# A change to a kernel

A Trainium2 kernel in raw Bass. Each change is traced through the code before it is run; then its result is given, and at the end why.

## The inputs

From the reference program:

~~~python
kernel_name = 'mk_decoder_postln_d1_seqx_r4_838ca9'
~~~

The reference program's inputs, by name, type and shape:

~~~text
x: float32 [2, 512, 1024]
ctx_4096: float32 [2, 1024, 1024]
L0_attn_in_proj_w: float32 [1024, 4096]
L0_attn_conv_w: float32 [2048, 4]
L0_attn_conv_b: float32 [2048]
L0_attn_x_proj_w: float32 [96, 2048]
L0_attn_dt_proj_w: float32 [2048, 64]
L0_attn_dt_bias: float32 [2048]
L0_attn_A_log: float32 [2048, 16]
L0_attn_D_param: float32 [2048]
L0_attn_out_proj_w: float32 [1024, 2048]
L0_attn_dt_ln_w: float32 [64]
L0_attn_B_ln_w: float32 [16]
L0_attn_C_ln_w: float32 [16]
L0_xattn_Wq: float32 [1536, 1024]
L0_xattn_Wk: float32 [384, 1024]
L0_xattn_Wv: float32 [384, 1024]
L0_xattn_Wo: float32 [1024, 1536]
L0_ffn_w1: float32 [3584, 1024]
L0_ffn_w1_scale: float32 [28, 8]
L0_ffn_w3: float32 [3584, 1024]
L0_ffn_w3_scale: float32 [28, 8]
L0_ffn_w2: float32 [1024, 3584]
L0_ffn_w2_scale: float32 [8, 28]
~~~

## The kernel

This version passes the check below. Parts that the changes do not touch are left out, as marked.

~~~python
from contextlib import ExitStack
import numpy as np
import concourse.bass as bass
from concourse import mybir
F32 = mybir.dt.float32
F32R = mybir.dt.float32r
ALU = mybir.AluOpType
ACT = mybir.ActivationFunctionType
AX_X = mybir.AxisListType.X
P = 128
B, L, H = 2, 512, 1024
TOK = B * L
HT = H // P
DIN, NS, R, KC = 2048, 16, 64, 4
IT = DIN // P
E = R + 2 * NS
CTX = 1024
NH, KV, HD = 16, 4, 96
G = NH // KV
S = CTX + L
ST = S // P
# ... lines 22 to 28 left out
TOP = 229344
class Phase:
    def __init__(self, nc):
        self.nc, self.banks, self.sems = nc, ExitStack(), []
    def bank(self, name, shape):
        return self.banks.enter_context(self.nc.psum_tensor(name, shape, F32))
    def sem(self, name):
        self.sems.append(self.nc.alloc_semaphore(name))
        return self.sems[-1]
# ... lines 38 to 43 left out
    def __init__(self, nc, phase, at=BASE):
        self.nc, self.phase, self.at = nc, phase, at
# ... lines 46 to 60 left out
def mamba_in(nc, res, d, xc):
    sb = Arena(nc, "in")
    def sem(n):
        return res.sem("in_" + n)
# ... lines 65 to 101 left out
    par_ld, bc_st = sem("par_ld"), sem("bc_st")
    x_hi_done, x_lo_done = sem("x_hi_done"), sem("x_lo_done")
    w_hi_done, w_lo_done = sem("w_hi_done"), sem("w_lo_done")
    init_done, zeroed = sem("init_done"), sem("zeroed")
# ... lines 106 to 120 left out
    with nc.Block() as block:
# ... lines 122 to 190 left out
        def _(act):
# ... lines 192 to 207 left out
            with act.Fori(0, IT // 2) as j:
                for s in range(2):
# ... lines 210 to 213 left out
                    nc.scalar.activation(xz[s][:, :, KC - 1:], ps[s][:], ACT.Copy).then_inc(left, 1)
                    act.wait_ge(conv_step, 4 * m + 4)
                    nc.scalar.activation(xc4[:, :, m, :], pre[s][:], ACT.Silu).then_inc(xc_done, 1)
                    act.wait_ge(zeroed, 5)
                    act.wait_ge(xproj_done, m)
                    act.wait_ge(xc_done, m + 1)
                    nc.scalar.activation(xc_hi[s][:], xc4[:, :, m, :], ACT.Copy).then_inc(xc_hi_done, 1)
# ... lines 221 to 223 left out
            nc.scalar.activation(ssm, ps_xp, ACT.Copy).then_inc(ssm_done, 1)
# ... lines 225 to 229 left out
            def exponentials(i):
# ... lines 231 to 236 left out
                for s in range(2):
                    act.wait_ge(part_done, 2 * (i + s) + 2)
                    nc.scalar.activation(ee[s][:], ee[s][:], ACT.Exp, scale=-1.0).then_inc(e_done, 1)
# ... lines 240 to 258 left out
        def _(dve):
# ... lines 260 to 265 left out
            nc.vector.memset(zero[:].bitcast(F32), 0.0).then_inc(zeroed, 1)
            nc.vector.memset(xpw_hi[1][:].bitcast(F32), 0.0).then_inc(zeroed, 1)
            nc.vector.memset(xpw_lo[1][:].bitcast(F32), 0.0).then_inc(zeroed, 1)
            nc.vector.memset(xc_hi[1][:].bitcast(F32), 0.0).then_inc(zeroed, 1)
            nc.vector.memset(xc_lo[1][:].bitcast(F32), 0.0).then_inc(zeroed, 1)
# ... lines 271 to 274 left out
            dve.wait_ge(par_ld, 16 * 8)
            with dve.Fori(0, IT // 2) as j:
                for s in range(2):
# ... lines 278 to 285 left out
                    nc.vector.tensor_scalar(acc[s][:], xz[s][:, :, 0:L], cw[:, m, 0:1], cb[:, bass.ds(m, 1)],
                                            ALU.mult, ALU.add).then_inc(conv_step, 1)
                    for t in range(1, KC):
                        a, o = (acc, pre) if t % 2 else (pre, acc)
                        dve.wait_ge(conv_step, 4 * m + t)
                        nc.vector.scalar_tensor_tensor(o[s][:], xz[s][:, :, t:t + L], cw[:, m, t:t + 1], a[s][:],
                                                       ALU.mult, ALU.add).then_inc(conv_step, 1)
# ... lines 293 to 301 left out
            nc.vector.scalar_tensor_tensor(ssm_n, ssm, lnw[:, 0:1], sq, ALU.mult, ALU.mult).then_inc(n_done, 1)
            def softplus(i):
                for s in range(2):
# ... lines 305 to 307 left out
                    nc.vector.tensor_scalar(dd[s][:], ee[s][:], 1.0, -1.0, ALU.add, ALU.add).then_inc(one_done, 1)
# ... lines 309 to 311 left out
                for s in range(2):
                    dve.wait_ge(l_done, i + s + 1)
                    dve.wait_ge(rest_done, i + s + 1)
                    nc.vector.tensor_tensor(dd[s][:], dd[s][:], ll[s][:], ALU.add).then_inc(ln_done, 1)
                for s in range(2):
                    dve.wait_ge(ln_done, i + s + 1)
                    nc.vector.tensor_tensor(dd[s][:], dd[s][:], rl[s][:], ALU.add).then_inc(dt_done, 1)
            with dve.Fori(IT // 2 + 1, IT - 1) as j:
# ... lines 320 to 327 left out
            for s in range(2):
                dve.wait_ge(dt_done, IT - 1 + s)
                dve.wait_ge(u_st[s], 16 * (IT // 2 - 1))
                nc.vector.tensor_tensor(uu[s][:], dd[s][:], xc4[:, :, IT - 2 + s, :], ALU.mult).then_inc(u_done, 1)
        @block.gpsimd
        def _(pool):
            pool.wait_ge(par_ld, 16 * 8)
            pool.wait_ge(zeroed, 5)
            with pool.Fori(0, IT // 2) as j:
# ... lines 337 to 340 left out
            with pool.Fori(0, IT // 2 - 1) as j:
                for s in range(2):
                    pool.wait_ge(dt_done, 2 * j + s + 1)
                    pool.wait_ge(u_st[s], 16 * j)
                    nc.gpsimd.tensor_tensor(uu[s][:], dd[s][:], xc4[:, :, 2 * j + s, :], ALU.mult).then_inc(u_done, 1)
        @block.tensor
        def _(pe):
            def main(m, s):
                pe.wait_ge(w_lo_done, m + 1)
                pe.wait_ge(left, m)
                for k in range(HT):
                    pe.wait_ge(x_lo_done, k + 1)
                    for b in range(B):
                        c = slice(b * L, (b + 1) * L)
# ... lines 355 to 364 left out
            pe.wait_ge(zeroed, 5)
# ... lines 366 to 368 left out
            with pe.Fori(0, IT // 2) as j:
# ... lines 370 to 376 left out
            pe.wait_ge(par_ld, 16 * 8)
# ... lines 378 to 388 left out
            with pe.Fori(IT // 2 + 1, IT - 1) as j:
# ... lines 390 to 395 left out
def mamba_scan(nc, res, d, xc):
    sb = Arena(nc, "scan")
    def sem(n):
        return res.sem("scan_" + n)
    NIT = B * IT
    CG = 4
# ... lines 402 to 474 stand in the diff
            def load_spread(tile, src, done):
                for a in range(CG):
                    sp.dma_start(tile[a * CW:(a + 1) * CW], src.rearrange("(c d) l -> d c l", c=CG)).then_inc(done, 16)
            def load_rows(tile, b, row, done):
# ... lines 479 to 655 stand in the diff
            return res.sem(f"{phase}_ln_{n}")
        self.nc, self.v, self.summed = nc, v, summed
        self.mean_w, self.eps = mean_w, eps
        self.sq = sq
# ... lines 660 to 678 left out
    def add(self, dve, m):
        dve.wait_ge(self.set, 2)
        dve.wait_ge(self.total_done, m)
        self.nc.vector.tensor_tensor(self.total[:], self.total[:], self.tile(m), ALU.add).then_inc(self.total_done, 1)
# ... lines 683 to 688 left out
    def center(self, dve):
        for m in range(HT):
            self.center_tile(dve, m)
            if self.summed and m:
                self.add_square(dve, m - 1)
        if self.summed:
# ... lines 695 to 698 left out
    def add_square(self, dve, m):
# ... lines 700 to 702 left out
        self.nc.vector.tensor_tensor(self.sq_total[:], self.sq_total[:], self.sq[m % 2][:], ALU.add).then_inc(self.sq_used, 1)
    def variance(self, pe):
        if self.summed:
# ... lines 706 to 729 left out
    def scale(self, dve):
# ... lines 731 to 735 left out
        for m in range(self.by_vector):
            self.nc.vector.tensor_tensor(self.tile(m), self.tile(m), self.rstd[:], ALU.mult).then_inc(self.out_done, 1)
    def pool(self, pool):
        pool.wait_ge(self.rstd_done, 1)
        pool.wait_ge(self.c_done, HT)
        for m in range(self.by_vector, HT):
            self.nc.gpsimd.tensor_tensor(self.tile(m), self.tile(m), self.rstd[:], ALU.mult).then_inc(self.out_pool, 1)
    def wait_tile(self, eng, m):
        if m < self.by_vector:
            eng.wait_ge(self.out_done, m + 1)
        else:
            eng.wait_ge(self.out_pool, m - self.by_vector + 1)
# ... lines 748 to 753 left out
def project_norm_qkv(nc, res, d):
    sb = Arena(nc, "mid")
    def sem(n):
        return res.sem("mid_" + n)
    KT = IT
    NSTEP = B * KT
    KW = KV * HD
    KF = KW // P
    QF = NH * HD // P
    NCH = B * S // L
# ... lines 764 to 767 left out
    kb = [sb(f"kb{s}", [P, L]) for s in range(2)]
# ... lines 769 to 792 left out
    ps_k, ps_v, ps_q = ps[:, 0:2], ps[:, 2:4], ps[:, 4:8].rearrange("p (s b) l -> p s b l", s=2)
# ... lines 794 to 804 left out
    k_st = [sem(f"k_st{s}") for s in range(2)]
# ... lines 806 to 810 left out
    kv_hi_done, kv_lo_done = sem("kv_hi_done"), sem("kv_lo_done")
    wq_hi_done, wq_lo_done = sem("wq_hi_done"), sem("wq_lo_done")
    h_hi_done, h_lo_done = sem("h_hi_done"), sem("h_lo_done")
    k_mm, v_mm, kb_done, vb_done = sem("k_mm"), sem("v_mm"), sem("kb_done"), sem("vb_done")
# ... lines 815 to 817 left out
        for i, (first, last) in enumerate(((0, 3), (3, 5), (5, KT // 2 - 1))):
# ... lines 819 to 836 left out
    with nc.Block() as block:
# ... lines 838 to 886 left out
        def _(act):
# ... lines 888 to 935 left out
            def query(m, s):
                act.wait_ge(q_mm, m + 1)
                act.wait_ge(q_st[s], 16 * (m // 2))
                nc.scalar.activation(qb[s][:], ps_q[:, s], ACT.Copy).then_inc(qb_done, 1)
            for free in (kb_done, vb_done, qb_done):
                act.sem_inc(free, 2)
# ... lines 942 to 960 left out
        def _(dve):
# ... lines 962 to 966 left out
            def split_w(b):
                dve.wait_ge(kv_hi_done, b + 1)
# ... lines 969 to 974 left out
            def add(b):
                dve.wait_ge(used, KT * (b + 1) + 1)
                dve.wait_ge(v_ld, 16 * HT)
                for m in (range(HT), (2, 3, 0, 1, *range(4, HT)))[b]:
                    c = v[:, m, b * L:(b + 1) * L]
                    nc.vector.tensor_tensor(c, c, ps[:, m], ALU.add).then_inc(v_done, 1)
# ... lines 981 to 1007 left out
        def _(pool):
            with pool.Fori(0, NSTEP // 2) as j:
                for s in range(2):
                    pool.wait_ge(a_ld[s], 32 * (j + 1))
                    nc.gpsimd.tensor_tensor(a[s][:], a[s][:], gate[s][:], ALU.mult).then_inc(gated, 1)
        @block.tensor
        def _(pe):
# ... lines 1015 to 1022 left out
            def keys(q):
                s = q % 2
                pe.wait_ge(h_lo_done, q + 1)
                for i in range(KF):
                    n = KF * (q - B * CC) + i
                    pe.wait_ge(kb_done, n + 1)
# ... lines 1029 to 1032 left out
                    last.then_inc(k_mm, 1)
# ... lines 1034 to 1043 left out
            pe.sem_inc(used, 1)
            for b in range(B):
                step(KT * b, 0, start=True)
                step(KT * b + 1, 1)
                with pe.Fori(KT // 2 * b + 1, KT // 2 * (b + 1) - 1) as j:
# ... lines 1049 to 1064 left out
            for q in range(3, NCH):
# ... lines 1066 to 1070 left out
            with pe.Fori(0, QF // 2) as j:
# ... lines 1072 to 1079 left out
def attention(nc, res, d):
    sb = Arena(nc, "at")
    def sem(n):
        return res.sem("at_" + n)
# ... lines 1084 to 1086 left out
    NSL = 6
# ... lines 1088 to 1091 left out
    v = sb("v", [P, ST, HD])
# ... lines 1093 to 1095 left out
    v_hi = [sb(f"v_hi{s}", [P, ST, P], F32R) for s in range(2)]
    v_lo = [sb(f"v_lo{s}", [P, ST, P], F32R) for s in range(2)]
    q_hi = [sb(f"q_hi{s}", [HD + 1, L], F32R) for s in range(NQ)]
    q_lo = [sb(f"q_lo{s}", [HD, L], F32R) for s in range(NQ)]
    p = [sb(f"p{s}", [P, L]) for s in range(NSL)]
    p_hi = [sb(f"p_hi{s}", [P, L], F32R) for s in range(NSL)]
    p_lo = [sb(f"p_lo{s}", [P, L], F32R) for s in range(NSL)]
    neg_max = sb("neg_max", [P, QT, HD + 1], F32R)
    ident = sb("ident", [P, P])
# ... lines 1105 to 1107 left out
    NB = S // L
    ps_mx = res.bank("at_ps_mx", [P, NB, L])
    ps_s = [res.bank(f"at_ps_s{s}", [P, L]) for s in range(2)]
    ps_o = [res.bank(f"at_ps_o{s}", [P, L]) for s in range(2)]
    ps_t = res.bank("at_ps_t", [HD + 1, L])
# ... lines 1113 to 1116 left out
    kv_hi_done, kv_lo_done = sem("kv_hi_done"), sem("kv_lo_done")
    q_hi_done, q_lo_done = sem("q_hi_done"), sem("q_lo_done")
    mx_mm, max_done, t_mm, row_done = sem("mx_mm"), sem("max_done"), sem("t_mm"), sem("row_done")
    s_mm, p_hi_done, pv_mm = sem("s_mm"), sem("p_hi_done"), sem("pv_mm")
    exp_done = sem("exp_done")
    p_lo_done = sem("p_lo_done")
    rs_done, on_done = sem("rs_done"), sem("on_done")
    def heads(eng, body):
        with eng.Fori(0, NW // 2) as j:
            for s in range(2):
# ... lines 1127 to 1132 stand in the diff
            def load_kv(w):
                sp.dma_start(k[:], d["k"].rearrange("b (g e) s -> (b g) e s", g=KV)[w]).then_inc(kv_ld, 16)
                sp.dma_start(v[:], d["v"].rearrange("b g p t d -> (b g) p t d")[w]).then_inc(kv_ld, 16)
            def load_q(hd, s):
                sp.dma_start(q[s][:], d["q"].rearrange("b (h e) l -> (b h) e l", h=NH)[hd % NHD]).then_inc(q_ld[s], 16)
            def store(hd, s):
                sp.wait_ge(on_done, 3 * hd + 3)
                sp.dma_start(d["attn"][hd], on[s][:]).then_inc(on_st[s], 16)
            def body(hd, w, g, s):
                if g == 0:
                    sp.wait_ge(kv_lo_done, 2 * w + 2)
                    load_kv((w + 1) % NW)
                sp.wait_ge(q_lo_done, hd + 2)
                load_q(hd + 3, 1 - g % 2)
                store(hd, g % 2)
# ... lines 1148 to 1150 left out
            sp.dma_start(ident[:], d["ident"]).then_inc(id_ld, 16)
            sp.wait_ge(q_lo_done, 1)
            load_q(2, 0)
            heads(sp, body)
            store(NHD, 0)
# ... lines 1156 to 1161 left out
        def _(act):
            def split_kv(w, s, part):
                act.wait_ge(kv_ld, 32 * (w + 1))
                if part < 3:
                    c = slice(part * L, (part + 1) * L)
                    nc.scalar.activation(k_hi[s][0:HD, c], k[:, c], ACT.Copy).then_inc(kv_hi_done, 1)
                else:
                    c = slice((part - 3) * ST // 3, (part - 2) * ST // 3)
                    nc.scalar.activation(v_hi[s][:, c, 0:HD], v[:, c], ACT.Copy).then_inc(kv_hi_done, 1)
            def queries(hd, s):
                act.wait_ge(q_ld[s % 2], 16 * (hd // 2 + 1))
                nc.scalar.activation(q_hi[s][0:HD], q[s % 2][:], ACT.Copy).then_inc(q_hi_done, 1)
            def row(hd, s):
                act.wait_ge(t_mm, hd + 1)
                nc.scalar.activation(q_hi[s][HD:HD + 1], ps_t[HD:HD + 1], ACT.Copy).then_inc(row_done, 1)
            def body(hd, w, g, s):
                for t in range(ST):
                    n = ST * hd + t
                    act.wait_ge(s_mm, n + 1)
                    act.wait_ge(p_lo_done, n + 1)
                    nc.scalar.activation(p[t % NSL][:], ps_s[t % 2][:], ACT.Exp, scale=SCALE).then_inc(exp_done, 1)
                    act.wait_ge(exp_done, n + 3)
                    act.wait_ge(pv_mm, n + 1)
# ... lines 1185 to 1193 stand in the diff
            queries(0, 0)
            for part in range(6):
                split_kv(0, 0, part)
            queries(1, 1)
            act.wait_ge(id_ld, 16)
            nc.scalar.activation(ident_r[:], ident[:], ACT.Copy).then_inc(id_done, 1)
            row(0, 0)
            act.wait_ge(before_done, 1)
            heads(act, body)
# ... lines 1203 to 1209 stand in the diff
                nc.vector.tensor_tensor(v_lo[s][:, :, 0:HD], v[:], f32(v_hi[s][:, :, 0:HD]),
                                        ALU.subtract).then_inc(kv_lo_done, 1)
            def queries(hd, s):
                dve.wait_ge(q_hi_done, hd + 1)
# ... lines 1214 to 1219 left out
            def reciprocals(hd, e):
                dve.wait_ge(pv_mm, NSL + ST * hd)
                dve.wait_ge(on_done, 3 * hd)
                nc.vector.reciprocal(rs[HD:P], ps_o[1 - e][HD:P]).then_inc(rs_done, 1)
            def divide(hd, e):
                dve.wait_ge(rs_done, hd + 1)
                dve.wait_ge(on_st[e], 16 * (hd // 2))
                for c in range(0, HD, NB1):
                    nc.vector.tensor_tensor(on[e][c:c + NB1], ps_o[1 - e][c:c + NB1], rs[HD:P], ALU.mult).then_inc(on_done, 1)
            def body(hd, w, g, s):
                maximum(hd + 1, 0)
                maximum(hd + 1, 1)
                reciprocals(hd, g % 2)
                maximum(hd + 1, 2)
                divide(hd, g % 2)
                maximum(hd + 1, 3)
# ... lines 1236 to 1241 stand in the diff
                nc.vector.memset(k_hi[s][HD:HD + 1].bitcast(F32), 1.0).then_inc(set_done, 1)
            nc.vector.memset(v_hi[0][:, :, HD:P].bitcast(F32), 1.0).then_inc(set_done, 1)
            nc.vector.memset(v_lo[0][:, :, HD:P].bitcast(F32), 0.0).then_inc(set_done, 1)
            dve.wait_ge(set_done, SET)
# ... lines 1246 to 1253 left out
            heads(dve, body)
# ... lines 1255 to 1257 left out
        def _(pool):
            def body(hd, w, g, s):
                for t in range(ST):
                    n = ST * hd + t
                    pool.wait_ge(p_hi_done, n + 1)
                    pool.wait_ge(pv_mm, n + 1)
                    nc.gpsimd.tensor_tensor(p_lo[t % NSL][:], p[t % NSL][:], f32(p_hi[t % NSL][:]),
                                            ALU.subtract).then_inc(p_lo_done, 1)
            for t in range(NSL - LAG, NSL):
# ... lines 1267 to 1270 left out
            pool.sem_inc(p_lo_done, NSL)
            heads(pool, body)
        @block.tensor
        def _(pe):
            def maximum(hd, w, e, s, i):
                if i == 0:
                    pe.wait_ge(q_hi_done, hd + 1)
                    pe.wait_ge(kv_hi_done, 6 * w + 3)
                pe.wait_ge(max_done, QT * hd + i)
                for c in range(NB):
# ... lines 1281 to 1289 left out
            def scores(hd, t, e, s):
                pe.wait_ge(exp_done, ST * hd + t + 1)
                c = slice(t * P, (t + 1) * P)
# ... lines 1293 to 1295 left out
            def values(bank, t, s):
                three_passes(nc, ps_o[bank][:], v_hi[s][:, t], v_lo[s][:, t], p_hi[t % NSL][:], p_lo[t % NSL][:],
                             t == 0, t == ST - 1).then_inc(pv_mm, 1)
            def body(hd, w, g, s):
                e = g % 2
                pe.wait_ge(row_done, hd + 1)
                pe.wait_ge(q_lo_done, hd + 1)
                if g == 0:
                    pe.wait_ge(kv_lo_done, 2 * w + 2)
                for t in range(ST):
                    scores(hd, t, g, s)
                    pe.wait_ge(p_lo_done, NSL + ST * hd + t - LAG + 1)
                    if t < LAG:
                        values(1 - e, ST + t - LAG, s if g else 1 - s)
                    else:
                        if t == LAG:
                            pe.wait_ge(on_done, 3 * hd)
                        values(e, t - LAG, s)
                    if t in (0, 2, 5, 7):
                        nw = w + 1 if g == G - 1 else w
                        maximum(hd + 1, nw, (g + 1) % NQ, 1 - s if g == G - 1 else s, (0, 2, 5, 7).index(t))
                    if t == 10:
                        transposes(hd + 1)
# ... lines 1319 to 1323 left out
            nc.tensor.matmul(ps_o[1][:], v_hi[1][:, 0], p_hi[NSL - 1][:], start=True, stop=False).then_inc(before_done, 1)
            pe.sem_inc(pv_mm, NSL - LAG)
            transposes(0)
            heads(pe, body)
            for t in range(ST - LAG, ST):
                pe.wait_ge(p_lo_done, NSL + ST * (NHD - 1) + t + 1)
                values(1, t, 1)
def attention_out_feed_forward(nc, res, d, attn, out):
# ... lines 1332 to 1334 left out
    sb = Arena(nc, "ff")
    def sem(n):
        return res.sem("ff_" + n)
# ... lines 1338 to 1361 left out
    ps_y = [res.bank(f"ff_ps_y{s}", [P, B, L])[:] for s in range(2)]
# ... lines 1363 to 1392 left out
    with nc.Block() as block:
        @block.sync
        def _(sp):
# ... lines 1396 to 1435 left out
            def chunk(c, tiles, pairs):
                for f in range(tiles):
                    sp.wait_ge(w_lo_done, 2 * (CF * c + f) + 2)
                    load_w(CF * c + f + 2, f % 2)
                with sp.Fori(0, pairs) as j:
                    for s in range(2):
                        sp.wait_ge(w2_lo_done, HT * c + 2 * j + s + 1)
                        sp.dma_start(w2[s][:], d["w_2"][HT * c + 2 * j + s + 2]).then_inc(w2_ld[s], 16)
# ... lines 1444 to 1451 left out
        def _(act):
# ... lines 1453 to 1499 left out
            def chunk(c, last=False):
                for f in range(CF):
                    ff = CF * c + f
                    if f < CF - 1:
                        split_w(ff + 1, 1 - f % 2)
                    else:
                        for s in range(2):
                            split_w2(HT * c + s, s)
                    act.wait_ge(g_mm, ff + 2)
                    act.wait_ge(hf_done, ff)
                    nc.scalar.activation(sg[:], ps_g[:], ACT.Silu).then_inc(sg_done, 1)
                    act.wait_ge(hf_done, ff + 1)
                    act.wait_ge(y_mm, HT * c + 1)
                    nc.scalar.activation(h_hi[:, f], hf[:], ACT.Copy).then_inc(h_hi_done, 1)
                with act.Fori(0, HT // 2 - 1) as j:
                    for s in range(2):
                        split_w2(HT * c + 2 * j + s + 2, s)
                if not last:
                    split_w(CF * c + CF, 0)
# ... lines 1519 to 1527 left out
        def _(dve):
# ... lines 1529 to 1606 left out
            def chunk(c, last=False):
                for f in range(CF):
                    ff = CF * c + f
                    if f < CF - 1:
                        scale_w(ff + 1, 1 - f % 2)
                        rest_w(ff + 1, 1 - f % 2)
                    else:
                        for s in range(2):
                            scale_w2(HT * c + s, s)
                            rest_w2(HT * c + s, s)
                    dve.wait_ge(sg_done, ff + 1)
                    dve.wait_ge(u_mm, ff + 2)
                    dve.wait_ge(h_lo_done, ff)
                    nc.vector.tensor_tensor(hf[:], sg[:], ps_u[:], ALU.mult).then_inc(hf_done, 1)
                    dve.wait_ge(h_hi_done, ff + 1)
                    nc.vector.tensor_tensor(h_lo[:, f], hf[:], f32(h_hi[:, f]), ALU.subtract).then_inc(h_lo_done, 1)
                if last:
                    for b in range(B):
                        ln_y[b].setup()
                    for m in range(HT):
                        if m + 2 < HT:
                            scale_w2(HT * c + m + 2, m % 2)
                        add_y(c, m, m % 2)
                        if m + 2 < HT:
                            rest_w2(HT * c + m + 2, m % 2)
                        dve.wait_ge(y_done, HT * c + m + 2)
                        for b in range(B):
                            ln_y[b].add(dve, m)
                    return
                with dve.Fori(0, HT // 2 - 1) as j:
                    for s in range(2):
                        n = HT * c + 2 * j + s
                        scale_w2(n + 2, s)
                        add_y(c, 2 * j + s, s)
                        rest_w2(n + 2, s)
                scale_w(CF * c + CF, 0)
                rest_w(CF * c + CF, 0)
                for s in range(2):
                    add_y(c, HT - 2 + s, s)
# ... lines 1646 to 1657 left out
        def _(pe):
# ... lines 1659 to 1685 left out
            def chunk(c, tiles):
                for f in tiles:
                    ff = CF * c + f
                    pe.wait_ge(w_lo_done, 2 * ff + 1)
                    pe.wait_ge(sg_done, ff)
                    product(ps_g, f % 2).then_inc(g_mm, 1)
                    pe.wait_ge(w_lo_done, 2 * ff + 2)
                    pe.wait_ge(hf_done, ff)
                    product(ps_u, 2 + f % 2).then_inc(u_mm, 1)
                with pe.Fori(0, HT // 2) as j:
                    for s in range(2):
                        down(c, 2 * j + s, s)
# ... lines 1698 to 1728 left out
def decoder_layer(nc, d):
# ... lines 1730 to 1733 left out
    xc = nc.alloc_sbuf_tensor_at("xc", [P, B * IT, L], F32, offset=TOP - 4 * B * IT * L)
    attn = d["attn"][1:].rearrange("(b h) e l -> b (h e) l", b=B).rearrange("b (i p) l -> i p b l", p=P)
    def phase(f, *args):
        res = Phase(nc)
# ... lines 1738 to 1744 left out
def kernel(**inputs):
# ... lines 1746 to 1756 left out
    arrays = {
# ... lines 1758 to 1782 left out
        "sel": np.tile(np.eye(P // 4, dtype=np.float32), (4, 1)),
# ... lines 1784 to 1792 left out
~~~

## The check

Each version is built for the chip and then run in the instruction-level simulator with its race detector on. The run must end, and the outputs must be finite and agree with the reference within bounds. A version can fail by a data race, a semaphore race, a deadlock, NaN or inf, wrong values, a read of memory that it has not written, or a refusal by the build. The simulator fills memory that was never written with NaN and refuses most reads of bytes that still belong to an earlier tile.

## Change 1, to the kernel above

~~~diff
--- before.py
+++ after.py
@@ -402,73 +402,59 @@
     CW = P // CG
     NB = NS // CG
     NK = NS // 2
-    SL, SG, SA = 4, 4, 2
-    CB = 4
-    NCH = NIT // CB
-    PER_B = NCH // B
+    NP = NK * NIT
+    SL, SG, SA = 4, 4, 3
+    NSUM = NP // 2
     KW = KV * HD
     KF = KW // P
-    TOKS = CTX // PER_B
-    KEYS = tuple(divmod(n, HT) for n in range(KF * HT))
-    assert NB * CB >= len(KEYS) // 2 and NK == 2 * NB and NK % SG == 0
+    TOKS = 256
+    NCH = B * CTX // TOKS
+    BPC = NSUM // NCH
+    KPB = 2
     b_bc = sb("b_bc", [P, B, NB, L])
     c_bc = sb("c_bc", [P, B, NB, L])
     dt = [sb(f"dt{s}", [P, CG, L]) for s in range(2)]
     u = [sb(f"u{s}", [P, CG, L]) for s in range(2)]
     dbx = [sb(f"dbx{s}", [P, 2 * L]) for s in range(SL)]
     g = [sb(f"g{s}", [P, 2 * L]) for s in range(SG)]
-    xs = [sb(f"xs{s}", [P, L]) for s in range(2)]
     yb = [sb(f"yb{s}", [P, L]) for s in range(2)]
-    a_neg = sb("a_neg", [P, NIT, NS])
-    a_exp = sb("a_exp", [P, NIT, NS])
-    d_p = sb("d_p", [P, NIT])
+    a_neg = sb("a_neg", [P, IT, NS])
+    a_exp = sb("a_exp", [P, IT, NS])
+    d_p = sb("d_p", [P, IT])
     ident = sb("ident", [P, P])
     sel = sb("sel", [P, CW])
     d_diag = [sb(f"d_diag{s}", [P, P]) for s in range(2)]
     wk = sb("wk", [P, HT, KW])
     cx = sb("cx", [P, HT, TOKS])
-    kb = sb("kb", [P, TOKS])
+    kb = [sb(f"kb{s}", [P, TOKS]) for s in range(2)]
     assert sb.at <= TOP - 4 * NIT * L
     ps_a = [res.bank(f"scan_ps_a{s}", [P, 2 * L]) for s in range(SA)]
     ps_y = res.bank("scan_ps_y", [P, L])
-    ps_k = res.bank("scan_ps_k", [P, L])
+    ps_x = res.bank("scan_ps_x", [P, 2, TOKS])
     par_ld = sem("par_ld")
     b_ld = [sem(f"b_ld{b}") for b in range(B)]
     c_ld = [sem(f"c_ld{b}") for b in range(B)]
     dt_ld = [sem(f"dt_ld{s}") for s in range(2)]
     u_ld = [sem(f"u_ld{s}") for s in range(2)]
-    xs_ld = [sem(f"xs_ld{s}") for s in range(2)]
     y_st = [sem(f"y_st{s}") for s in range(2)]
     a_exp_done, a_done, diag_done = sem("a_exp_done"), sem("a_done"), sem("diag_done")
-    zeroed = sem("zeroed")
     a_ready, dbx_ready, epi_done = sem("a_ready"), sem("dbx_ready"), sem("epi_done")
     scanned = sem("scanned")
     g_ready, g_pool = sem("g_ready"), sem("g_pool")
     summed = sem("summed")
-    wk_ld, cx_ld, k_mm, kb_done, k_st = sem("wk_ld"), sem("cx_ld"), sem("k_mm"), sem("kb_done"), sem("k_st")
-    SUM0 = 2 * SG
+    wk_ld, cx_ld, k_mm, kb_done = sem("wk_ld"), sem("cx_ld"), sem("k_mm"), sem("kb_done")
+    k_st = [sem(f"k_st{s}") for s in range(2)]
     BY_POOL = (0, NK // 2)
-    BY_DVE = tuple(k for k in range(NK) if k not in BY_POOL)
     BEHIND = SL - 1
-    def dve_pairs(it, k):
-        return len(BY_DVE) * it + sum(j < k for j in BY_DVE)
-    def pool_pairs(it, k):
-        return len(BY_POOL) * it + sum(j < k for j in BY_POOL)
-    def wait_product(eng, it, k):
-        if k in BY_POOL:
-            eng.wait_ge(g_pool, pool_pairs(it, k) + 1)
-        else:
-            eng.wait_ge(g_ready, dve_pairs(it, k) + 1)
-    def blocks(eng, body):
-        def chunk(j, b):
-            for s in range(CB):
-                body(CB * j + s, j, s, b)
-        for b in range(B):
-            chunk(PER_B * b, b)
-            with eng.Fori(PER_B * b + 1, PER_B * (b + 1)) as j:
-                chunk(j, b)
-    def is_first(it):
-        return isinstance(it, int) and it == 0
+    def by_pool(n):
+        return n % NK in BY_POOL
+    def dve_pairs(n):
+        return sum(not by_pool(i) for i in range(n))
+    def pool_pairs(n):
+        return sum(by_pool(i) for i in range(n))
+    def unit_end(q):
+        c, i = divmod(q, KF)
+        return BPC * c + (HT * (i + 1) - 1) // KPB
     with nc.Block() as block:
         @block.sync
         def _(sp):
@@ -479,177 +465,176 @@
                 for a in range(CG):
                     r = row + NB * a
                     sp.dma_start(tile[a * CW:(a + 1) * CW, b], d["bc"][b, r:r + NB].partition_broadcast(CW)).then_inc(done, 16)
-            def load_dt(it, s):
-                load_spread(dt[s], d["dt"][it], dt_ld[s])
-            def load_xs(it, s):
-                sp.dma_start(xs[s][:], xc[:, it]).then_inc(xs_ld[s], 16)
-            def load_u(it, s):
-                load_spread(u[s], d["u"][it], u_ld[s])
-            def store(it, s):
+            def load_dt(it):
+                load_spread(dt[it % 2], d["dt"][it], dt_ld[it % 2])
+            def load_u(it):
+                load_spread(u[it % 2], d["u"][it], u_ld[it % 2])
+            def store(it):
                 sp.wait_ge(epi_done, it + 1)
-                sp.dma_start(d["y"][it], yb[s][:]).then_inc(y_st[s], 16)
+                sp.dma_start(d["y"][it], yb[it % 2][:]).then_inc(y_st[it % 2], 16)
             def load_chunk(c):
-                sp.dma_start(cx[:], d["ctx"][c // 2][:, :, bass.ds((c % 2) * TOKS, TOKS)]).then_inc(cx_ld, 16)
-            def body(it, j, s, last=False):
-                if not is_first(it):
-                    store(it - 1, (s - 1) % 2)
-                if not (last and s >= CB - 2):
-                    sp.wait_ge(a_ready, 2 * NK * it + 2 * NK)
-                    load_dt(it + 2, s % 2)
-                    sp.wait_ge(dbx_ready, NK * it + NK)
-                    load_u(it + 2, s % 2)
-                    sp.wait_ge(summed, SUM0 + CG * NB * it + CG)
-                    load_xs(it + 2, s % 2)
-                if s == CB - 1 and not last:
-                    sp.wait_ge(k_mm, KF * j + KF)
-                    load_chunk(j + 1)
-            load_dt(0, 0)
+                sp.dma_start(cx[:], d["ctx"][c // 2][:, :, (c % 2) * TOKS:(c % 2 + 1) * TOKS]).then_inc(cx_ld, 16)
+            load_dt(0)
             load_rows(b_bc, 0, 0, b_ld[0])
-            load_u(0, 0)
+            load_u(0)
             load_rows(c_bc, 0, NS, c_ld[0])
-            load_xs(0, 0)
-            load_dt(1, 1)
-            load_u(1, 1)
-            load_xs(1, 1)
+            load_dt(1)
+            load_u(1)
             sp.dma_start(wk[:], d["w_k"]).then_inc(wk_ld, 16)
             load_chunk(0)
             load_rows(b_bc, 1, 0, b_ld[1])
             load_rows(c_bc, 1, NS, c_ld[1])
-            for s in range(CB):
-                body(s, 0, s)
-            with sp.Fori(1, NCH - 1) as j:
-                for s in range(CB):
-                    body(CB * j + s, j, s)
-            for s in range(CB):
-                body(NIT - CB + s, NCH - 1, s, last=True)
-            store(NIT - 1, (NIT - 1) % 2)
+            for it in range(NIT):
+                if it:
+                    store(it - 1)
+                if it + 2 < NIT:
+                    sp.wait_ge(a_ready, 3 * NK * (it + 1))
+                    load_dt(it + 2)
+                    sp.wait_ge(dbx_ready, NK * (it + 1))
+                    load_u(it + 2)
+                c, last = divmod(it + 1, NIT // NCH)
+                if last == 0 and c < NCH:
+                    sp.wait_ge(k_mm, KF * c)
+                    load_chunk(c)
+            store(NIT - 1)
             for s in range(2):
                 sp.wait_ge(y_st[s], 16 * NIT // 2)
-            sp.wait_ge(k_st, 16 * KF * NCH)
+                sp.wait_ge(k_st[s], 16 * KF * NCH // 2)
         @block.scalar
         def _(act):
-            def diagonal(it, s):
-                nc.scalar.activation(d_diag[s][:], ident[:], ACT.Copy, scale=d_p[:, bass.ds(it, 1)]).then_inc(diag_done, 1)
-            def store_keys(j, b, i):
-                act.wait_ge(k_mm, KF * j + i + 1)
-                act.wait_ge(k_st, 16 * (KF * j + i))
-                nc.scalar.activation(kb[:], ps_k[:, 0:TOKS], ACT.Copy).then_inc(kb_done, 1)
-                act.wait_ge(kb_done, KF * j + i + 1)
-                act.dma_start(d["k"][b, i * P:(i + 1) * P, bass.ds((j - PER_B * b) * TOKS, TOKS)], kb[:]).then_inc(k_st, 16)
-            def after(it, s):
-                act.wait_ge(summed, SUM0 + CG * NB * it + CG * NB)
-                act.wait_ge(y_st[s], 16 * (it // 2))
-                nc.scalar.activation(yb[s][:], ps_y[:], ACT.Copy).then_inc(epi_done, 1)
-            def body(it, j, s, b):
-                act.wait_ge(dt_ld[s % 2], 16 * CG * (it // 2 + 1))
-                for k in range(NK):
-                    n = NK * it + k
-                    if k == 3 and not is_first(it):
-                        after(it - 1, (s - 1) % 2)
-                    for i in range(KF):
-                        if NK * s + k == 2 * (4 * i + 3) + 6:
-                            store_keys(j, b, i)
-                    if k == 6 and not (isinstance(it, int) and it == NIT - 1):
-                        act.wait_ge(summed, SUM0 + CG * NB * it + CG)
-                        diagonal((it + 1) % NIT, (s + 1) % 2)
-                    act.wait_ge(scanned, SL + n - SA + 1)
-                    for h in range(2):
-                        c = 2 * (k % 2) + h
-                        nc.scalar.activation(ps_a[k % SA][:, h * L + h:(h + 1) * L], dt[s % 2][:, c, h:L], ACT.Exp,
-                                             scale=a_neg[:, it, 2 * k + h:2 * k + h + 1]).then_inc(a_ready, 1)
-            act.dma_start(a_exp[:, 0:IT, :], d["a_log"]).then_inc(par_ld, 16)
-            act.dma_start(a_exp[:, IT:NIT, :], d["a_log"]).then_inc(par_ld, 16)
-            for b in range(B):
-                act.dma_start(d_p[:, b * IT:(b + 1) * IT], d["d_param"]).then_inc(par_ld, 16)
+            def diagonal(it):
+                nc.scalar.activation(d_diag[it % 2][:], ident[:], ACT.Copy, scale=d_p[:, it % IT:it % IT + 1]).then_inc(diag_done, 1)
+            def store_keys(q):
+                c, i = divmod(q, KF)
+                b, at = divmod(c * TOKS, CTX)
+                act.wait_ge(k_mm, q + 1)
+                act.wait_ge(k_st[q % 2], 16 * (q // 2))
+                nc.scalar.activation(kb[q % 2][:], ps_x[:, q % 2], ACT.Copy).then_inc(kb_done, 1)
+                act.wait_ge(kb_done, q + 1)
+                act.dma_start(d["k"][b, i * P:(i + 1) * P, at:at + TOKS], kb[q % 2][:]).then_inc(k_st[q % 2], 16)
+            def after(it):
+                act.wait_ge(summed, CG * NB * (it + 1))
+                act.wait_ge(y_st[it % 2], 16 * (it // 2))
+                nc.scalar.activation(yb[it % 2][:], ps_y[:], ACT.Copy).then_inc(epi_done, 1)
+            def free_a(n):
+                if by_pool(n):
+                    act.wait_ge(scanned, n + 1)
+                else:
+                    act.wait_ge(g_ready, dve_pairs(n) + 1)
+            act.dma_start(a_exp[:], d["a_log"]).then_inc(par_ld, 16)
+            act.dma_start(d_p[:], d["d_param"]).then_inc(par_ld, 16)
             act.dma_start(ident[:], d["ident"]).then_inc(par_ld, 16)
             act.dma_start(sel[:], d["sel"]).then_inc(par_ld, 16)
-            act.wait_ge(par_ld, 16 * 6)
+            act.wait_ge(par_ld, 16 * 4)
             nc.scalar.activation(a_exp[:], a_exp[:], ACT.Exp).then_inc(a_exp_done, 1)
             act.wait_ge(a_exp_done, 1)
             nc.scalar.activation(a_neg[:], a_exp[:], ACT.Copy, scale=-1.0).then_inc(a_done, 1)
             act.wait_ge(a_done, 1)
-            diagonal(0, 0)
-            blocks(act, body)
-            after(NIT - 1, (NIT - 1) % 2)
+            diagonal(0)
+            for n in range(NP):
+                it, k = divmod(n, NK)
+                if k == 0:
+                    act.wait_ge(dt_ld[it % 2], 16 * CG * (it // 2 + 1))
+                if k == 3 and it:
+                    after(it - 1)
+                for q in range(KF * NCH):
+                    if n == 2 * unit_end(q) + 6:
+                        store_keys(q)
+                if k == 6 and it + 1 < NIT:
+                    act.wait_ge(summed, CG * NB * it + CG)
+                    diagonal(it + 1)
+                if n >= SA:
+                    free_a(n - SA)
+                at = ps_a[n % SA]
+                for h in range(2):
+                    c = 2 * (k % 2) + h
+                    e = 2 * k + h
+                    nc.scalar.activation(at[:, h * L + h:(h + 1) * L], dt[it % 2][:, c, h:L], ACT.Exp,
+                                         scale=a_neg[:, it % IT, e:e + 1]).then_inc(a_ready, 1)
+                nc.scalar.activation(at[:, L:L + 1], ident[:, 0:1], ACT.Copy, scale=0.0).then_inc(a_ready, 1)
+            after(NIT - 1)
         @block.vector
         def _(dve):
-            def times_c(n, it, k, b):
-                dve.wait_ge(scanned, SL + n + 1)
-                v = g[k % SG][:].rearrange("p (h l) -> p h l", h=2)
-                nc.vector.tensor_tensor(v, v, c_bc[:, b, k // 2].unsqueeze(1).to_broadcast([P, 2, L]),
+            def times_c(n):
+                dve.wait_ge(scanned, n + 1)
+                if n >= SG:
+                    dve.wait_ge(summed, CG * ((n - SG) // 2 + 1))
+                nc.vector.tensor_tensor(g[n % SG][:].rearrange("p (h l) -> p h l", h=2),
+                                        ps_a[n % SA][:].rearrange("p (h l) -> p h l", h=2),
+                                        c_bc[:, n // (NP // B), n % NK // 2].unsqueeze(1).to_broadcast([P, 2, L]),
                                         ALU.mult).then_inc(g_ready, 1)
-            def body(it, j, s, b):
-                for k in range(NK):
-                    n = NK * it + k
-                    if k % 2 == 0:
-                        dve.wait_ge(summed, SUM0 + 2 * (n - SG) + CG)
-                    dve.wait_ge(dbx_ready, n + 1)
-                    dve.wait_ge(a_ready, 2 * n + 2)
-                    nc.vector.tensor_tensor_scan(g[k % SG][:], ps_a[k % SA][:], dbx[k % SL][:], 0.0,
-                                                 ALU.mult, ALU.add).then_inc(scanned, 1)
-                    if (k - 1) % NK in BY_POOL or (is_first(it) and k == 0):
-                        continue
-                    before = isinstance(it, int) and k == 0
-                    if isinstance(it, int) and it % IT == 0 and k == 2:
-                        dve.wait_ge(c_ld[b], 16 * CG)
-                    times_c(n - 1, it, (k - 1) % NK, (it - 1) // IT if before else b)
-            for s in range(SA):
-                nc.vector.memset(ps_a[s][:, L:L + 1], 0.0).then_inc(zeroed, 1)
-            dve.wait_ge(zeroed, SA)
-            dve.sem_inc(scanned, SL)
-            blocks(dve, body)
-            times_c(NK * NIT - 1, NIT, NK - 1, B - 1)
+            for n in range(NP):
+                dve.wait_ge(dbx_ready, n + 1)
+                dve.wait_ge(a_ready, 3 * n + 3)
+                if by_pool(n) and n >= SG:
+                    dve.wait_ge(summed, CG * ((n - SG) // 2 + 1))
+                out = g[n % SG] if by_pool(n) else ps_a[n % SA]
+                nc.vector.tensor_tensor_scan(out[:], ps_a[n % SA][:], dbx[n % SL][:], 0.0, ALU.mult, ALU.add).then_inc(scanned, 1)
+                if n and not by_pool(n - 1):
+                    if n % (NP // B) == 2:
+                        dve.wait_ge(c_ld[n // (NP // B)], 16 * CG)
+                    times_c(n - 1)
+            times_c(NP - 1)
         @block.gpsimd
         def _(pool):
-            def times_c(it, k, b):
-                v = g[k % SG][:].rearrange("p (h l) -> p h l", h=2)
+            def times_c(n):
+                v = g[n % SG][:].rearrange("p (h l) -> p h l", h=2)
+                b = n // (NP // B)
                 pool.wait_ge(c_ld[b], 16 * CG)
-                pool.wait_ge(scanned, SL + NK * it + k + 1)
-                nc.gpsimd.tensor_tensor(v, v, c_bc[:, b, k // 2].unsqueeze(1).to_broadcast([P, 2, L]),
+                pool.wait_ge(scanned, n + 1)
+                nc.gpsimd.tensor_tensor(v, v, c_bc[:, b, n % NK // 2].unsqueeze(1).to_broadcast([P, 2, L]),
                                         ALU.mult).then_inc(g_pool, 1)
-            def body(it, j, s, b):
-                pool.wait_ge(u_ld[s % 2], 16 * CG * (it // 2 + 1))
-                pool.wait_ge(b_ld[b], 16 * CG)
-                for k in range(NK):
-                    pool.wait_ge(scanned, NK * it + k + 1)
-                    c = 2 * (k % 2)
-                    nc.gpsimd.tensor_tensor(dbx[k % SL][:].rearrange("p (h l) -> p h l", h=2), u[s % 2][:, c:c + 2],
-                                            b_bc[:, b, k // 2].unsqueeze(1).to_broadcast([P, 2, L]),
-                                            ALU.mult).then_inc(dbx_ready, 1)
-                    if k - BEHIND in BY_POOL:
-                        times_c(it, k - BEHIND, b)
-            blocks(pool, body)
+            for n in range(NP):
+                it, k = divmod(n, NK)
+                b = it // IT
+                if k == 0:
+                    pool.wait_ge(u_ld[it % 2], 16 * CG * (it // 2 + 1))
+                    pool.wait_ge(b_ld[b], 16 * CG)
+                if n >= SL:
+                    pool.wait_ge(scanned, n - SL + 1)
+                c = 2 * (k % 2)
+                nc.gpsimd.tensor_tensor(dbx[n % SL][:].rearrange("p (h l) -> p h l", h=2), u[it % 2][:, c:c + 2],
+                                        b_bc[:, b, k // 2].unsqueeze(1).to_broadcast([P, 2, L]),
+                                        ALU.mult).then_inc(dbx_ready, 1)
+                if n >= BEHIND and by_pool(n - BEHIND):
+                    times_c(n - BEHIND)
         @block.tensor
         def _(pe):
-            def body(it, j, s, b):
-                def key_product(n):
-                    i, k = KEYS[n]
-                    if n == 0:
-                        pe.wait_ge(wk_ld, 16)
-                        pe.wait_ge(cx_ld, 16 * (j + 1))
-                    if k == 0:
-                        pe.wait_ge(kb_done, KF * j + i)
-                    last = nc.tensor.matmul(ps_k[:, 0:TOKS], wk[:, k, i * P:(i + 1) * P], cx[:, k], start=k == 0, stop=k == HT - 1)
-                    if k == HT - 1:
-                        last.then_inc(k_mm, 1)
-                pe.wait_ge(epi_done, it)
-                pe.wait_ge(diag_done, it + 1)
-                pe.wait_ge(xs_ld[s % 2], 16 * (it // 2 + 1))
+            def wait_product(n):
+                if by_pool(n):
+                    pe.wait_ge(g_pool, pool_pairs(n) + 1)
+                else:
+                    pe.wait_ge(g_ready, dve_pairs(n) + 1)
+            def key_product(c, m):
+                i, k = divmod(m, HT)
+                q = KF * c + i
+                if m == 0:
+                    pe.wait_ge(wk_ld, 16)
+                    pe.wait_ge(cx_ld, 16 * (c + 1))
+                if k == 0 and q >= 2:
+                    pe.wait_ge(kb_done, q - 1)
+                last = nc.tensor.matmul(ps_x[:, q % 2], wk[:, k, i * P:(i + 1) * P], cx[:, k], start=k == 0, stop=k == HT - 1)
+                if k == HT - 1:
+                    last.then_inc(k_mm, 1)
+            pe.wait_ge(par_ld, 16 * 4)
+            for t in range(NSUM):
+                it, m = divmod(t, NB)
+                if m == 0:
+                    if it:
+                        pe.wait_ge(epi_done, it)
+                    pe.wait_ge(diag_done, it + 1)
+                    for c in range(CG):
+                        strip = slice(c * CW, (c + 1) * CW)
+                        nc.tensor.matmul(ps_y[strip], d_diag[it % 2][:, strip], xc[:, it], start=True, stop=False)
+                wait_product(2 * t)
+                wait_product(2 * t + 1)
                 for c in range(CG):
-                    q = slice(c * CW, (c + 1) * CW)
-                    nc.tensor.matmul(ps_y[q], d_diag[s % 2][:, q], xs[s % 2][:], start=True, stop=False)
-                for m in range(NB):
-                    wait_product(pe, it, 2 * m)
-                    wait_product(pe, it, 2 * m + 1)
-                    for c in range(CG):
-                        h = c % 2
-                        nc.tensor.matmul(ps_y[c * CW:(c + 1) * CW], sel[:], g[(2 * m + c // 2) % SG][:, h * L:(h + 1) * L],
-                                         start=False, stop=m == NB - 1).then_inc(summed, 1)
-                    for n in range(2 * (NB * s + m), min(2 * (NB * s + m) + 2, len(KEYS))):
-                        key_product(n)
-            pe.sem_inc(summed, SUM0)
-            pe.wait_ge(par_ld, 16 * 6)
-            blocks(pe, body)
+                    h = c % 2
+                    nc.tensor.matmul(ps_y[c * CW:(c + 1) * CW], sel[:], g[(2 * t + c // 2) % SG][:, h * L:(h + 1) * L],
+                                     start=False, stop=m == NB - 1).then_inc(summed, 1)
+                c, at = divmod(t, BPC)
+                for i in range(KPB * at, min(KPB * (at + 1), KF * HT)):
+                    key_product(c, i)
 class Norm:
     def __init__(self, nc, res, phase, v, mean_w, eps, sq, std, rstd, ps_mean, ps_var, summed=False, shared=0, like=None):
         def sem(n):
@@ -1127,6 +1112,7 @@
                 for g in range(G):
                     body(2 * G * j + G * s + g, 2 * j + s, g, s)
     SET, POOL_SET = 5, 2 + 2 * LAG
+    SPLIT_AT = ((1, 4), (1, 7), (1, 10), (2, 1), (2, 4), (2, 9))
     with nc.Block() as block:
         @block.sync
         def _(sp):
@@ -1185,9 +1171,10 @@
                     nc.scalar.activation(p_hi[t % NSL][:], p[t % NSL][:], ACT.Copy).then_inc(p_hi_done, 1)
                     if t == 6:
                         queries(hd + 2, (g + 2) % NQ)
-                    if 5 <= t <= 10 and g == 1:
-                        act.wait_ge(pv_mm, NSL + ST * G * w)
-                        split_kv(w + 1, 1 - s, t - 5)
+                    if (g, t) in SPLIT_AT:
+                        if SPLIT_AT.index((g, t)) == 0:
+                            act.wait_ge(pv_mm, NSL + ST * G * w)
+                        split_kv(w + 1, 1 - s, SPLIT_AT.index((g, t)))
                     if t == 10:
                         row(hd + 1, (g + 1) % NQ)
             act.sem_inc(exp_done, 2)
@@ -1203,7 +1190,7 @@
         @block.vector
         def _(dve):
             def split_k(w, s):
-                dve.wait_ge(kv_hi_done, 6 * w + 6)
+                dve.wait_ge(kv_hi_done, 6 * w + 3)
                 nc.vector.tensor_tensor(k_lo[s][:], k[:], f32(k_hi[s][0:HD]), ALU.subtract).then_inc(kv_lo_done, 1)
             def split_v(w, s):
                 dve.wait_ge(kv_hi_done, 6 * w + 6)
@@ -1236,6 +1223,7 @@
                 queries(hd + 2, (g + 2) % NQ)
                 if g == 1:
                     split_k(w + 1, 1 - s)
+                if g == 2:
                     split_v(w + 1, 1 - s)
             nc.vector.memset(neg_max[:].bitcast(F32), 0.0).then_inc(set_done, 1)
             for s in range(2):
~~~

### Trace

**Step 1. The hunks.**
- Scan constants and buffers: `SA` goes 2→3, `TOKS` is 256, `NP`=8·32=256, `NSUM`=128, `NCH`=2·1024/256=8, `BPC`=16, `KF`=384/128=3. `xs`, `zeroed` and `SUM0` go. `kb` and `k_st` are doubled. `ps_k` becomes `ps_x` [P,2,256]. `a_neg`, `a_exp`, `d_p` shrink to `IT` rows.
- SP: unrolled loop, `a_ready` counted in threes, `load_xs` dropped.
- ACT: `free_a`, a third activation writing `at[:, L:L + 1]`, `par_ld` at 64, `store_keys(q)` on `ps_x[:, q % 2]`.
- DVE: the scan writes in place into `ps_a` for non-pool pairs; `times_c` reads `ps_a`, writes `g`.
- POOL: unrolled, waits on `scanned` rebased.
- PE: reads `xc[:, it]` directly; `key_product` writes `ps_x[:, q % 2]`.
- Attention: `SPLIT_AT` spreads the six `split_kv` parts over g=1 and g=2; `split_k` waits `6 * w + 3`; `split_v` moves to g=2.

**Step 2. PSUM space.** Each `ps_a` is 1024 fp32 = 4 KiB = 2 banks; three take 6. `ps_y` takes 1. `ps_x` is 2·256·4 = 2048 bytes, 1 bank. The total is 8 of 8 banks, so it fits. The consequence: both halves of `ps_x` lie in one bank, on all 128 partitions. SBUF: the old `TOKS` was 1024/(8/2)=256, so `wk` and `cx` keep their size; `xs` (4 KiB) leaves, one `kb` (1 KiB) arrives. The total shrinks.

**Step 3. Operand legality.** The in-place scan has one PSUM input (`ps_a`) and one SBUF input (`dbx`), with an fp32 PSUM output. DVE `times_c` has one PSUM input and `c_bc` from SBUF. POOL touches only `g`, `dbx`, `u`, `b_bc`, `c_bc`, all SBUF. PE reads `xc[:, it]`, fp32 [128,512] in SBUF, written by the Silu in `mamba_in`; the phase boundary lines are left out.

**Step 4. The `ps_a` ring.** ACT at pair n writes columns 0..511, then 513..1023, then 512 with zero: every column is rewritten, three increments each. DVE waits `a_ready >= 3n+3`. Reuse is guarded by `free_a(n - 3)`. At n=3, pair 0 is a pool pair and the last reader is scan 0: wait `scanned >= 1`. At n=4, pair 1: `g_ready >= dve_pairs(1)+1 = 1`, raised by `times_c(1)`. At n=255, pair 252 (k=4) is a pool pair: `scanned >= 253`. `times_c(n)` waits `scanned >= n+1` before reading the in-place result. The ring is closed by `free_a`.

**Step 5. The `g` ring and `summed`.** Group t increments `summed` four times. `g[n % 4]` last held pair n−4, read in group (n−4)//2. At n=4 the wait is 4·(0+1)=4; at n=5 also 4; at n=255 it is 4·126=504, the end of group 125. Right. `after(it)` waits 16·(it+1), `diagonal(it + 1)` waits 16·it+4, past the matmuls that read `d_diag` of it−1. `ps_y` is rewritten only after `epi_done >= it`.

**Step 6. `dbx`, loads, cycles.** POOL overwrites `dbx[n % 4]` after `scanned >= n−3`, scan n−4. SP reloads `dt` after 24·(it+1) and `u` after 8·(it+1). For a cycle: `after(it - 1)` at n=8it+3 needs pair 8it−1, whose `times_c` follows scan 8it, which needs only ACT pair 8it. POOL `times_c(0)` at n=3 needs scan 0. No cycle appears. `load_chunk(c)` at it=4c−1 waits `k_mm >= 3c`; chunk c−1 finishes at t=16(c−1)+11.

**Step 7. Key schedule.** PE issues two key matmuls per t. Unit i occupies `at` = 4i..4i+3. `unit_end(0)`=3, `unit_end(1)`=7, `unit_end(2)`=11. ACT stores q at n = 12, 20, 28 for chunk 0; the last is q=23 at n=2·123+6=252, inside `NP`. Each `k_st[s]` gets 12 stores = 192, matching 16·3·8/2.

**Step 8. Is ACT's read of `ps_x[:, q % 2]` kept apart from PE's writes to the other half?** ACT: `act.wait_ge(k_mm, q + 1)`, then `activation(kb[q % 2][:], ps_x[:, q % 2], ACT.Copy)`. PE for unit q: `if k == 0 and q >= 2: pe.wait_ge(kb_done, q - 1)`, which waits for the copy of unit q−2 only. The removed line was `pe.wait_ge(kb_done, KF * j + i)`, which waited for the copy of the immediately preceding unit.

Take q=0 and q=1. PE writes `ps_x[:, 1]` at t=4,5,6,7 with no `kb_done` wait. ACT copies `ps_x[:, 0]` just before the exponentials of pair 12. Indirect order, matmul by matmul:
- Before the copy ACT has waited `summed >= 16` (`after(0)` at n=11), `free_a(8)` and `k_mm >= 1`. These cover PE work through t=3 only.
- PE t=4 needs products 8 and 9. `times_c(9)` follows scan 10, which needs ACT pair 10, issued before the copy. So the key matmuls of t=4 do not wait for the copy.
- PE t=5 needs product 11. `times_c(11)` follows scan 12, which needs `a_ready >= 39`, ACT pair 12, issued after the copy. The matmuls of t=5 onward follow later ACT instructions.
- The copy does not wait for t=4: `k_mm` rises to 2 only at t=7, and `summed` 20 is not awaited until n=14.

So the two key matmuls at t=4 (m=8, 9) write the bank while ACT may be reading its other half, and no semaphore orders them either way. The Trainium skill, page "PSUM — Partial Sum Buffer", states that two engines on the same bank and quadrant at once raise a collision error even at disjoint columns, and that guarding must go by bank and quadrant, not by address. The same gap recurs for i=0→1 and 1→2 in every chunk. In time the two fall close together: both are released around the scan of pairs 9 and 10. The `start=True` at m=8 clears only written-bits of the bank; unit 0 is finished, so its data survive. The fault is the unordered bank access.

**Step 9. Attention.** `kv_hi_done` order is unchanged: parts 0–2 (keys) at g=1, t=4,7,10; parts 3–5 (values) at g=2. `split_k(w + 1)` waits 6(w+1)+3, the three key parts it reads. `split_v` waits 6(w+1)+6, reached at g=2, t=9. Cycle test: ACT reaching g=2, t=9 needs `s_mm` from PE, whose head needs `row_done` and `q_lo_done` hd+1 and `max_done` for hd+1; DVE issues those maxima before `split_v` in the same body, and the `queries` for `q_lo_done` hd+1 two bodies earlier. PE needs `kv_lo_done >= 2(w+1)+2` only at g=0 of the next group. The `pv_mm` wait at part 0, now t=4, asks for the end of the previous group's values, done at t<`LAG` of g=0; it precedes all six parts. SP reloads `k`, `v` only after `kv_lo_done`. Nothing is open in the printed lines.

**Step 10. Weighing.** Space, operand rules, rings, counts and the attention reschedule close. One place stays open: `ps_x` packs two key buffers in one PSUM bank, and PE's first writes of unit q+1 are unordered with ACT's copy of unit q, first at t=4 against n=12. It is met in the scan phase, before any attention code. The forecast is a data race reported as a PSUM bank conflict; the version would pass only if that conflict went unflagged, since the addresses are disjoint.

Verdict before the run: it fails with a data race (chance of passing: 27 in 100).

### Result

The version failed with a data race.

~~~text
PsumBankConflict: PSUM bank conflict (core 0): PE WRITE(scan_ps_x) and the earlier Activation READ(scan_ps_x) both use PSUM bank 7, partitions 0-31, and nothing orders them: the earlier instruction is Activation instruction #217 and engine PE is only synchronized with Activation instructions through #213.
Prior Instruction I-1957 : ACT Activation wait:S[scan_k_st0]>=0 out=[dt.float32@scan_kb0_1470_set:[[256, 128], [1, 256]]] in=[dt.float32@scan_ps_x_set:[[512, 128], [1, 256]], 0, 1, 0] func=ActivationFunctionType.Copy  update:S[scan_kb_done]++1
Current Instruction I-5462 :  PE Matmult out=[dt.float32@scan_ps_x_set+256:[[512, 128], [1, 256]]] in=[dt.float32@scan_cx_1469_set:[[2048, 128], [1, 256]], dt.float32@scan_wk_1468_set+128:[[3072, 128], [1, 128]]] start_tensor_calc=True stop_tensor_calc=False tile_size=(128, 128) tile_position=(0, 0) 
~~~

## Trying a fix

Step 8 found this fault. I-1957 is `store_keys(0)` copying `ps_x` half 0; I-5462 is unit 1's first key matmul (`scan_ps_x_set+256`, weights +128). PE is synchronized only through Activation #213, not #217. A repair can make each unit await the preceding unit's copy.

~~~diff
--- before.py
+++ after.py
@@ -612,6 +612,6 @@
                     pe.wait_ge(wk_ld, 16)
                     pe.wait_ge(cx_ld, 16 * (c + 1))
-                if k == 0 and q >= 2:
-                    pe.wait_ge(kb_done, q - 1)
+                if k == 0 and q:
+                    pe.wait_ge(kb_done, q)
                 last = nc.tensor.matmul(ps_x[:, q % 2], wk[:, k, i * P:(i + 1) * P], cx[:, k], start=k == 0, stop=k == HT - 1)
                 if k == HT - 1:
~~~

Unit q now starts after copies 0 to q-1, while `k_mm` already holds copy q behind unit q, so the bank has one user at a time. The new risk is a cycle: PE at t=4 awaits the copy at n=12, whose earlier waits need PE only through t=3. The same spacing holds for every later unit, and chunk boundaries leave more room. Space is unchanged. A fault hidden later, in left-out attention lines, remains possible. Chance of passing: 87 in 100.

The patched version passed the check.

The run confirms that the unit-by-unit wait removes the conflict and that the check finds no second fault behind it; the patched version was not run on a chip. The patch cures the fault. It gives up the overlap of a unit's first two key matmuls with the preceding unit's copy; the doubled `kb` and `k_st` stay. The attention hunks passed along with the rest, not alone. No other printed place shows the same slip.

## Why change 1 failed

The rule comes from the Trainium skill, page "PSUM — Partial Sum Buffer": two engines must be kept apart per bank and quadrant, even at disjoint columns. Before the change, `pe.wait_ge(kb_done, KF * j + i)` protected the single `ps_k` buffer. A chip would be harmed whenever the two accesses overlap: the page gives a collision error and wrong reads (not run).

The trace in hindsight. The forecast before the run of change 1 was right. Step 8 decided it, resting on step 2's finding that `ps_x` is one bank. Step 8's account of t=4 is incomplete: besides products 8 and 9, PE also waits `epi_done >= 1` there (it=1, m=0), which ties it to `after(0)` at n=11, later than the pair 10 that step 8 names. That copy of `ps_y` still precedes the key copy at n=12, so the conclusion of step 8 holds. Step 3 (`xc` across the phase boundary) and step 9 rested on left-out lines; the patched version keeps that code and passes. The result settles step 10's doubt: disjoint addresses in one bank are flagged.

To carry over. When a PSUM buffer is doubled as two halves of one allocation, add up its bytes per partition. If both halves lie in one 2 KiB bank on the same quadrants, one engine's accesses to one half must be ordered with another engine's accesses to the other half, so the wait cannot be relaxed to two units back unless other waits order the two, as they do here from one chunk to the next.
